# A change to a kernel

A Trainium2 kernel in raw Bass. Each change is traced through the code before it is run; then its result is given, and at the end why.

## The inputs

From the reference program:

~~~python
kernel_name = 'mk_conv_seq_d2_conv_nchw128_4f1c5e'
~~~

The reference program's inputs, by name, type and shape:

~~~text
x: float32 [4, 128, 64, 64]
L0_conv_norm_w: float32 [128]
L0_conv_norm_b: float32 [128]
L0_conv_qkv_w: float32 [384, 128]
L0_conv_qkv_b: float32 [384]
L0_conv_proj_w: float32 [128, 128]
L0_conv_proj_b: float32 [128]
L1_conv_w1: float32 [128, 128, 3, 3]
L1_conv_g1: float32 [128]
L1_conv_b1: float32 [128]
L1_conv_w_off: float32 [18, 128, 3, 3]
L1_conv_b_off: float32 [18]
L1_conv_w2: float32 [128, 128, 3, 3]
L1_conv_g2: float32 [128]
L1_conv_b2: float32 [128]
~~~

## The kernel

This version passes the check below. Parts that the changes do not touch are left out, as marked.

~~~python
import concourse.bass as bass
from concourse import mybir
from contextlib import ExitStack
F32 = mybir.dt.float32
F16 = mybir.dt.float16
I32 = mybir.dt.int32
ALU = mybir.AluOpType
ACT = mybir.ActivationFunctionType
AX = mybir.AxisListType
B, C, HH, WW = 4, 128, 64, 64
N = HH * WW
NG_SIZE = C // 32
EPS = 1e-5
NCH = N // 512
SBQ = 256
NSB = N // SBQ
UPS = 8
GPS = N // 256
LAG = 3
PSCALE = 2.0 ** 14
TAPS = 9
NOFF = 2 * TAPS
WIN = 6
BLOCKS = WIN // 2
UNITS = 3 * BLOCKS
REACH = float(WIN // 2 - 1)
SHIFTS = (HH + WIN - 1) // WIN
GAP = WIN * (SHIFTS + 1)
HALF_TILES = 16
XT_WINDOWS = 2 * HALF_TILES + WIN - 1
ROWS = 2 * WIN * SHIFTS + (B - 1) * (HH + GAP) + GAP + 32 + XT_WINDOWS
TOP = WIN // 2
OPEN = 32
W_QKV, W_PROJ = 0, 3 * C
W_1 = W_PROJ + C
W_2 = W_1 + TAPS * C
W_OFF = W_2 + TAPS * C
W_MM = W_OFF + TAPS * NOFF
V_NW, V_NB, V_BQ, V_BK, V_BV, V_BP, V_G1, V_B1, V_G2, V_B2 = range(W_MM, W_MM + 10)
W_BOFF = W_MM + 10
W_ALL = W_BOFF + NOFF
K_ID, K_GRP, K_ONE, K_YC = 0, 128, 256, 384
K_JH = K_YC + TAPS
K_YI = K_JH + WIN
K_ALL = K_YI + WW
GN_STEPS = 9
L1_VAR1, L1_AB1, L1_MAX, L1_GT, L1_FLAG, L1_VAR2, L1_AB2 = 2, 5, 9, 11, 14, 16, 19
def build(nc, x, weights, consts, out):
    x1_dram = nc.dram_tensor("x1_scratch", [B, C, N], F32, kind="Internal").ap()
    xt_dram = nc.dram_tensor("xt_scratch", [ROWS * WW, 2 * C], F16, kind="Internal").ap()
# ... lines 51 to 53 left out
    with ctx:
        def sem(name):
            return ctx.enter_context(nc.semaphore(name))
        def sb_in(scope, name, shape, dt):
            return scope.enter_context(nc.sbuf_tensor(name, shape, dt))
        WF = sb_in(ctx, "weights_f32", [128, W_ALL], F32)
        WH = sb_in(ctx, "weights_hi", [128, W_MM], F16)
        WL = sb_in(ctx, "weights_lo", [128, W_MM], F16)
        CN = sb_in(ctx, "constants", [128, K_ALL], F32)
        OW1 = sb_in(ctx, "offset_w_hi_lo", [128, TAPS, 2 * NOFF], F16)
        OW2 = sb_in(ctx, "offset_w_hi_zero", [128, TAPS, 2 * NOFF], F16)
        SM = sb_in(ctx, "small", [128, 64], F32)
        ZT = sb_in(ctx, "zeros_f16", [128, 768], F16)
        CNT = sb_in(ctx, "pass_counts", [1, 2], I32)
        ident = CN[:, K_ID:K_ID + 128]
        l0 = ExitStack()
        XIN = sb_in(l0, "x_image", [128, N], F32)
# ... lines 71 to 78 left out
        P = sb_in(l0, "probs", [128, 2, 2, N], F32)
# ... lines 80 to 83 left out
        XR = sb_in(l0, "x_residual", [128, 2, SBQ], F32)
        XO = sb_in(l0, "x1_out", [128, 2, SBQ], F32)
        NM = sb_in(l0, "neg_max", [128, 2, 2, 4], F32)
        NMF = sb_in(l0, "neg_max_row", [128, 2, 2, 1], F32)
        LS = sb_in(l0, "chunk_sums", [128, 2, 2, 4], F32)
        AL = sb_in(l0, "chunk_rescale", [128, 2, 2, 4], F32)
        BE = sb_in(l0, "chunk_factor", [128, 2, 2, 4], F32)
        TS = sb_in(l0, "sum_scratch", [128, 2, 2, 6], F32)
        GATE = sb_in(l0, "pool_gate", [128, 4], F32)
        ST6 = sb_in(l0, "gn_stats", [128, NCH, 6], F32)
        l0.close()
        l1 = ExitStack()
        Y = sb_in(l1, "y1_then_z", [128, B, N], F32)
        OFF = sb_in(l1, "offsets", [128, B * 32, NOFF], F32)
        PY = sb_in(l1, "sample_cols", [128, B * 32, TAPS], F32)
        BS = sb_in(l1, "bn_stats", [128, B * NCH, 6], F32)
        XS = sb_in(l1, "xt_stage", [128, 2, 4, 2 * C], F16)
        l1a = ExitStack()
        XC = sb_in(l1a, "x1_rows", [128, 4, 512], F32)
        PDh = sb_in(l1a, "padded_hi", [128, HH + 2, WW + 2], F16)
        PDl = sb_in(l1a, "padded_lo", [128, HH + 2, WW + 2], F16)
        HT = sb_in(l1a, "h1_rows", [128, 4, 512], F32)
        OE = sb_in(l1a, "offset_rows", [128, 2, 512], F32)
        OR = sb_in(l1a, "offset_parts", [128, B * 32, 2 * NOFF], F32)
        l1a.close()
        l1b = ExitStack()
        XT = sb_in(l1b, "xt_windows", [128, 2, 2, (XT_WINDOWS + 1) // 2, 2 * C], F16)
        HX = sb_in(l1b, "row_hats", [128, 2, HALF_TILES * TAPS, WIN], F32)
        DD = sb_in(l1b, "col_distance", [128, 2, TAPS, WW], F32)
        HY = sb_in(l1b, "col_hats", [128, 2, TAPS, WW], F32)
        SS = sb_in(l1b, "interp", [128, 2, TAPS, WIN, WW], F32)
        STh = sb_in(l1b, "interpT_hi", [128, 3, 384], F16)
        STl = sb_in(l1b, "interpT_lo", [128, 3, 384], F16)
        SOh = sb_in(l1b, "sampled_hi", [128, 3, 384], F16)
        SOl = sb_in(l1b, "sampled_lo", [128, 3, 384], F16)
        l1b.close()
        l1c = ExitStack()
        FX = sb_in(l1c, "final", [128, 4 * B, N // 4], F32)
        l1c.close()
        l1.close()
        PS = ctx.enter_context(nc.psum_tensor("psum", [128, 8, 512], F32))
        s_w = sem("weights_loaded")
        s_k = sem("constants_loaded")
        s_zf = sem("zero_rows_stored")
        s_open = sem("opened")
        s_set = sem("setup_steps")
        s_wh = sem("weights_hi_ready")
        s_ws = sem("weights_ready")
        s_bp = sem("bias_product")
        s_pz = sem("pool_cleared")
        s_x = sem("image_loaded")
        s_xr = [sem(f"residual_loaded{i}") for i in range(2)]
        s_xo = [sem(f"x1_stored{i}") for i in range(2)]
        s_xc = [sem(f"rows_loaded{i}") for i in range(4)]
        s_xs = [sem(f"xt_stored{i}") for i in range(2)]
        s_ld = [sem(f"windows_loaded{i}") for i in range(2)]
        s_fx = [sem(f"final_loaded{i}") for i in range(B)]
        s_fo = sem("final_stored")
        names = dict(
            gn="gn_steps", gp="gn_product", rs="gn_rstd", h32="h_affine", hh="h_hi_ready", hl="h_lo_ready",
            qkv="qkv_product", evh="qkv_hi_ready", evl="qkv_lo_ready",
            S="scores", mx="chunk_max", exp="chunk_exp", nm="row_max", al="rescale", bc="sum_steps",
            be="factor", pp="probs_scaled", T="probs_transposed", hi="probsT_hi_ready", lo="probsT_lo_ready",
            av="values", oh="attn_hi_ready", ol="attn_lo_ready", pj="projected", x1="x1_ready",
            chi="rows_hi_ready", clo="rows_lo_ready", cv="conv1", ye="y1_ready", bs="y1_stats",
            hA="h1_ready", hp="h1_split", of="offset_conv", oe="offset_rows_ready", ot="offset_transposed",
            oc="offset_copied", xt="h1_transposed", xth="h1T_hi_ready", xe="h1T_ready",
            hd="row_distance", hb="row_abs", hx="row_hats_ready", pq="interp_part_ready", dd="distance_ready", ab="distance_abs", hy="col_hat_ready", pr="interp_ready",
            tt="interp_transposed", th="interpT_hi_ready", tl="interpT_lo_ready", mm="sampled",
            xh="sampled_hi_ready", xl="sampled_lo_ready", c2="conv2", z="z_added", dsh="shift_steps",
            l1="bn_steps", l1p="bn_rstd", fl="flag_product", fz="z_cleared", fr="final_sum", fa="final_relu")
        s = {k: sem(v) for k, v in names.items()}
        def after(eng, key, count):
            eng.wait_ge(s[key], count + OPEN)
        def stored(eng, slot_sem, n):
            eng.wait_ge(slot_sem, n * 16 + OPEN)
        def vec(i):
            return WF[:, i:i + 1]
        block = ctx.enter_context(nc.Block())
        def product(eng, key, hid, q, tl, half, par, dx):
            after(eng, "hx", hid + 1)
            after(eng, "hy", q + 1)
            after(eng, "tt", (q - 1) * UNITS)
            hy = HY[:, par, 3 * dx:3 * dx + 3, None, :].to_broadcast([128, 3, WIN, WW])
            hx = HX[:, half, bass.ds(tl * TAPS + 3 * dx, 3), :].rearrange("p k j -> p (k j)")
            eng.tensor_tensor(SS[:, par, 3 * dx:3 * dx + 3, :, :], hy, hx[:, :, None].to_broadcast([128, 3 * WIN, WW]),
                              ALU.mult).then_inc(s[key], 1)
        @block.sync
        def _(sp):
# ... lines 173 to 177 left out
            for i in range(B + 1):
                r0 = i * (HH + GAP)
                dst = xt_dram[r0 * WW:(r0 + GAP) * WW, :].rearrange("(p a b) c -> p a (b c)", p=128, b=3)
                sp.dma_start(dst, ZT[:, None, :].to_broadcast([128, GAP * WW // 384, 768])).then_inc(s_zf, 16)
            def superblocks(b):
                with sp.Fori(0, NSB // 2) as t:
                    for par in range(2):
                        after(sp, "x1", b * NSB + t * 2 + (par - 1))
                        sp.dma_start(XR[:, par, :], x[b, :, bass.ds(t * (2 * SBQ) + par * SBQ, SBQ)]).then_inc(s_xr[par], 16)
                    for par in range(2):
                        after(sp, "x1", b * NSB + t * 2 + (par + 1))
                        sp.dma_start(x1_dram[b, :, bass.ds(t * (2 * SBQ) + par * SBQ, SBQ)], XO[:, par, :]).then_inc(s_xo[par], 16)
            with sp.Fori(0, B - 1) as b:
                after(sp, "hl", (b + 1) * NCH)
                sp.dma_start(XIN[:, :], x[b + 1]).then_inc(s_x, 16)
                superblocks(b)
            superblocks(B - 1)
            for par in range(2):
                stored(sp, s_xo[par], B * NSB // 2)
            with sp.Fori(0, B) as b:
                for rb in range(NCH):
                    after(sp, "clo", b * NCH + (rb - 3))
                    sp.dma_start(XC[:, rb % 4, :], x1_dram[b, :, 512 * rb:512 * rb + 512]).then_inc(s_xc[rb % 4], 16)
            with sp.Fori(0, B) as b:
                for rb in range(NCH):
                    after(sp, "xe", b * NCH + (rb + 1))
                    row = b * (HH + GAP) + (GAP + 8 * rb)
                    sp.dma_start(xt_dram[bass.ds(row * WW, 8 * WW), :].rearrange("(t p) c -> p t c", p=128),
                                 XS[:, rb % 2, :, :]).then_inc(s_xs[rb % 2], 16)
            for i in range(2):
                stored(sp, s_xs[i], B * NCH // 2)
            sp.wait_ge(s_zf, 16 * (B + 1))
            after(sp, "l1", L1_FLAG)
            npass = sp.value_load(CNT[0:1, 0:1], min_val=1, max_val=2 * SHIFTS + 1)
            first = sp.value_load(CNT[0:1, 1:2], min_val=0, max_val=SHIFTS)
            with sp.Fori(0, npass) as n:
                with sp.Fori(0, B) as b:
                    for half in range(2):
                        row = (n + first) * WIN + b * (HH + GAP) + (GAP - TOP + 32 * half - WIN * SHIFTS)
                        after(sp, "z", n * 128 + b * 32 + (half - 1) * HALF_TILES)
                        for odd in range(2):
                            for w0, w1 in ((0, 10), (10, XT_WINDOWS // 2 + 1 - odd)):
                                src = xt_dram[bass.ds((row + (odd + 2 * w0)) * WW, (w1 - w0) * 128), :]
                                sp.dma_start(XT[:, half, odd, w0:w1, :],
                                             src.rearrange("(w p) c -> p w c", p=128)).then_inc(s_ld[half], 16)
            for i in range(4 * B):
                if i == 0:
                    after(sp, "z", npass * 128 - HALF_TILES)
                if i == 4:
                    after(sp, "z", npass * 128)
                sp.dma_start(FX[:, i, :], x1_dram[i // 4, :, 1024 * (i % 4):1024 * (i % 4) + 1024]).then_inc(s_fx[i // 4], 16)
            for i in range(4 * B):
                after(sp, "fa", i + 1)
                sp.dma_start(out[i // 4, :, 1024 * (i % 4):1024 * (i % 4) + 1024], FX[:, i, :]).then_inc(s_fo, 16)
            sp.wait_ge(s_fo, 4 * B * 16)
        @block.gpsimd
        def _(po):
            for k in s:
                po.sem_inc(s[k], OPEN)
            for k in s_xo + s_xs:
                po.sem_inc(k, OPEN)
            po.sem_inc(s_open, 1)
            po.memset(ZT[:, :], 0.0).then_inc(s_pz, 1)
            po.memset(OW2[:, :, :], 0.0).then_inc(s_pz, 1)
            po.memset(SM[:, 0:1], -0.5).then_inc(s_pz, 1)
            po.memset(SM[:, 1:2], 1.0).then_inc(s_pz, 1)
            po.wait_ge(s_pz, 4)
            with po.Fori(0, B) as b:
                after(po, "gn", b * GN_STEPS + 6)
                po.tensor_tensor(SM[:, 8:9], SM[:, 7:8], SM[:, 0:1], ALU.pow).then_inc(s["rs"], 1)
                with po.Fori(0, NSB // 2) as t:
                    for par in range(2):
                        for i in range(2):
# ... lines 251 to 255 left out
                                pj = P[:, par, i, 1024 * j:1024 * j + 1024]
                                po.tensor_scalar(pj, pj, BE[:, par, i, j:j + 1], PSCALE, ALU.mult, ALU.mult).then_inc(s["pp"], 1)
            after(po, "x1", B * NSB)
            after(po, "pj", B * NSB)
            po.memset(OE[:, :, :], 0.0)
            for t in (PDh, PDl):
                po.memset(t[:, 0, :], 0.0)
                po.memset(t[:, HH + 1, :], 0.0)
                po.memset(t[:, 1:HH + 1, 0:1], 0.0)
                po.memset(t[:, 1:HH + 1, WW + 1:WW + 2], 0.0).then_inc(s_pz, 1)
            after(po, "l1", L1_VAR1)
            po.tensor_tensor(SM[:, 12:13], SM[:, 11:12], SM[:, 0:1], ALU.pow).then_inc(s["l1p"], 1)
            after(po, "hA", B * NCH)
            for b in range(B):
                po.memset(Y[:, b, :], 0.0).then_inc(s["fz"], 1)
            after(po, "l1", L1_FLAG)
            npass = po.value_load(CNT[0:1, 0:1], min_val=1, max_val=2 * SHIFTS + 1)
            def distance(q, tile, par):
                after(po, "hy", q - 1)
                py = PY[:, bass.ds(tile, 1), :].rearrange("p a k -> p (a k)")
                po.tensor_tensor(DD[:, par, :, :], CN[:, K_YI:K_YI + WW][:, None, :].to_broadcast([128, TAPS, WW]),
                                 py[:, :, None].to_broadcast([128, TAPS, WW]), ALU.subtract).then_inc(s["dd"], 1)
            def products(hid, q, tl, half, par):
                for dx in (1, 2):
                    product(po, "pq", hid, q, tl, half, par, dx)
            def row_distance(half, t0):
                po.tensor_tensor(HX[:, half, :, :].rearrange("p (t k) j -> p t k j", k=TAPS),
                                 CN[:, K_JH:K_JH + WIN][:, None, None, :].to_broadcast([128, HALF_TILES, TAPS, WIN]),
                                 OFF[:, bass.ds(t0, HALF_TILES), 0:TAPS][:, :, :, None].to_broadcast([128, HALF_TILES, TAPS, WIN]),
                                 ALU.subtract).then_inc(s["hd"], 1)
            with po.Fori(0, npass) as n:
                after(po, "pr", n * 128)
                row_distance(0, 0)
                distance(n * 128, 0, 0)
                distance(n * 128 + 1, 1, 1)
                def half_tiles(b, half, last):
                    hid, t0 = n * (2 * B) + b * 2 + half, b * 32 + half * HALF_TILES
                    q0 = n * 128 + t0
                    with po.Fori(0, HALF_TILES // 2 - 1) as u:
                        for par in range(2):
                            tl = u * 2 + par
# ... lines 297 to 310 left out
        def _(act):
            act.wait_ge(s_open, 1)
            act.wait_ge(s_set, 1)
            act.activation(WH[:, :], WF[:, 0:W_MM], ACT.Copy).then_inc(s_wh, 1)
            def unit(b, sb, par, k, older, scores, late, values):
                if late:
                    par_, sb_ = (par, sb) if k else (1 - par, sb - 1)
                    i, j = divmod((k - 1) % UPS, 4)
                    U = b * (NSB * UPS) + sb * UPS + (k - 1)
# ... lines 320 to 324 left out
                    if j == 3:
                        V = b * (2 * NSB) + sb_ * 2 + i
# ... lines 327 to 329 left out
                if values is not None:
                    back, g0 = values
                    for g in (g0, g0 + 1):
                        G = b * (NSB * GPS) + (sb - back) * GPS + g
                        after(act, "T", G + 1)
                        after(act, "av", G - 3)
                        act.activation(PTh[:, g % 4, :], PS[:, 4 + g % 2, :], ACT.Copy).then_inc(s["hi"], 1)
                    if g0 == 2 and older is not None:
                        attn_out(b, sb - 2, par)
            def attn_out(b, sb, par):
                after(act, "av", b * (NSB * GPS) + sb * GPS + GPS)
                act.activation(Oh[:, par, :], PS[:, 6 + par, 0:SBQ], ACT.Copy, scale=1.0 / PSCALE).then_inc(s["oh"], 1)
            def h_hi(b, c):
                if c == 0:
                    after(act, "qkv", b * 3 * NCH)
                after(act, "h32", b * NCH + (c + 1))
                act.activation(HNh[:, 512 * c:512 * c + 512], XIN[:, 512 * c:512 * c + 512], ACT.Copy).then_inc(s["hh"], 1)
            for c in range(NCH):
                h_hi(0, c)
            def image(b, more):
                after(act, "av", b * NSB * GPS)
                for u in range(3 * NCH):
# ... lines 352 to 354 left out
                    if kind == 2:
                        act.activation(dst, PS[:, u % 8, :], ACT.Copy).then_inc(s["evh"], 1)
                    else:
                        bias = SM[:, 2:3] if kind == 0 else vec(V_BK)
                        act.activation(dst, PS[:, u % 8, :], ACT.Identity, bias=bias).then_inc(s["evh"], 1)
                schedule(act, b, unit, next_norm(more, hi=lambda c: h_hi(b + 1, c)))
                attn_out(b, NSB - 1, (NSB - 1) % 2)
# ... lines 362 to 367 left out
            def conv1_out(m, bank):
                after(act, "cv", m + 1)
                act.activation(Y[:, :, :].rearrange("p b n -> p (b n)")[:, bass.ds(m * 512, 512)], PS[:, bank, :],
                               ACT.Copy).then_inc(s["ye"], 1)
            def conv1_image(b, first):
                for rb in range(NCH):
                    act.wait_ge(s_xc[rb % 4], (b * 2 + (rb // 4 + 1)) * 16)
                    after(act, "cv", b * NCH + (min(rb + 2, NCH) - NCH))
                    act.activation(PDh[:, 1 + 8 * rb:9 + 8 * rb, 1:WW + 1],
                                   XC[:, rb % 4, :].rearrange("p (r w) -> p r w", w=WW), ACT.Copy).then_inc(s["chi"], 1)
                    if rb >= 2 or not first:
                        conv1_out(b * NCH + (rb - 2), (rb - 2) % 4)
            conv1_image(0, True)
            with act.Fori(1, B) as b:
                conv1_image(b, False)
            for m in (B * NCH - 2, B * NCH - 1):
                conv1_out(m, m % 4)
            after(act, "l1", L1_AB1)
            after(act, "ye", B * NCH)
            def h1_staged(m, par):
                after(act, "xt", m + 1)
                act.wait_ge(s_xs[par], (m - par) * 8 + OPEN)
                src = PS[:, 4 + par, :].rearrange("p (t c) -> p t c", c=C)
                act.activation(XS[:, par, :, 0:C], src, ACT.Copy).then_inc(s["xth"], 1)
            def offset_rows(m, par):
                after(act, "of", m + 1)
                after(act, "ot", m - 1)
                act.activation(OE[0:2 * NOFF, par, :], PS[0:2 * NOFF, par, :], ACT.Copy).then_inc(s["oe"], 1)
            def offset_pixels(m, par):
                after(act, "ot", m + 1)
                src = PS[:, 2 + par, :].rearrange("p (t k) -> p t k", t=4)[:, :, 0:2 * NOFF]
                act.activation(OR[:, bass.ds(m * 4, 4), :], src, ACT.Copy).then_inc(s["oc"], 1)
            def offset_image(b, rbs, first):
                for rb in rbs:
                    n = b * NCH + rb
                    if rb < NCH:
                        after(act, "hp", n - 3)
                        after(act, "xt", n - 3)
                        ys = Y[:, bass.ds(b, 1), 512 * rb:512 * rb + 512].rearrange("p a n -> p (a n)")
                        act.activation(HT[:, rb % 4, :], ys, ACT.Relu, scale=SM[:, 13:14], bias=SM[:, 15:16]).then_inc(s["hA"], 1)
                    if rb < NCH + 2 and (rb >= 2 or not first):
                        h1_staged(n - 2, rb % 2)
                    if rb < NCH + 3 and (rb >= 3 or not first):
                        offset_rows(n - 3, (rb + 1) % 2)
                    if rb >= 4 or not first:
                        offset_pixels(n - 4, rb % 2)
            offset_image(0, range(NCH), True)
            with act.Fori(1, B) as b:
                offset_image(b, range(NCH), False)
            offset_image(B - 1, range(NCH, NCH + 4), False)
            after(act, "l1", L1_FLAG)
            after(act, "xe", B * NCH)
            npass = act.value_load(CNT[0:1, 0:1], min_val=1, max_val=2 * SHIFTS + 1)
            def sampled(q, dx):
                after(act, "mm", q * UNITS + (BLOCKS * dx + BLOCKS))
                after(act, "c2", q * 3 + (dx - 2))
                act.activation(SOh[:, dx, :], PS[:, 3 + dx, 0:384], ACT.Copy).then_inc(s["xh"], 1)
            def col_abs(q, par):
                after(act, "dd", q + 1)
                act.activation(DD[:, par, :, :], DD[:, par, :, :], ACT.Abs).then_inc(s["ab"], 1)
            def col_hat(q, par):
                after(act, "ab", q + 1)
                after(act, "pr", q - 1)
                after(act, "pq", q * 2 - 2)
                act.activation(HY[:, par, :, :], DD[:, par, :, :], ACT.Relu, scale=-1.0, bias=1.0).then_inc(s["hy"], 1)
            def row_abs(hid, half):
                after(act, "hd", hid + 1)
                act.activation(HX[:, half, :, :], HX[:, half, :, :], ACT.Abs, bias=SM[:, 31:32]).then_inc(s["hb"], 1)
            def row_hat(hid, half):
                after(act, "hb", hid + 1)
                act.activation(HX[:, half, :, :], HX[:, half, :, :], ACT.Relu, scale=-1.0, bias=1.0).then_inc(s["hx"], 1)
            with act.Fori(0, npass) as n:
                after(act, "dsh", n + B * NCH)
                row_abs(n * (2 * B), 0)
# ... lines 442 to 444 left out
                def tile(b, half, q, tl, par, cur, prev, nxt):
                    for v in range(UNITS):
                        if cur:
                            after(act, "tt", q * UNITS + (v + 1))
                            after(act, "mm", q * UNITS + (v - 2))
                            act.activation(STh[:, v % 3, :], PS[:, v % 3, 0:384], ACT.Copy).then_inc(s["th"], 1)
                        if nxt and v == 0:
                            col_abs(q + 1, 1 - par)
# ... lines 453 to 466 left out
        def _(ve):
            step = [0]
            def link(ins):
                step[0] += 1
                ins.then_inc(s_set, 1)
                ve.wait_ge(s_set, step[0])
# ... lines 473 to 487 left out
            def beta(b, sb, par, i):
                V = b * (2 * NSB) + sb * 2 + i
                after(ve, "al", V + 1)
                t = TS[:, par, i, :]
                ve.tensor_tensor(t[:, 0:4], AL[:, par, i, :], LS[:, par, i, :], ALU.mult).then_inc(s["bc"], 1)
                after(ve, "bc", V * 3 + 1)
                ve.reduce_sum(t[:, 4:5], t[:, 0:4], AX.X).then_inc(s["bc"], 1)
                after(ve, "bc", V * 3 + 2)
                ve.reciprocal(t[:, 5:6], t[:, 4:5]).then_inc(s["bc"], 1)
                after(ve, "bc", V * 3 + 3)
                ve.tensor_scalar(BE[:, par, i, :], AL[:, par, i, :], t[:, 5:6], None, ALU.mult).then_inc(s["be"], 1)
            def attn_out(b, sb, par):
                after(ve, "oh", b * NSB + sb + 1)
                ve.scalar_tensor_tensor(Ol[:, par, :], PS[:, 6 + par, 0:SBQ], 1.0 / PSCALE, Oh[:, par, :],
                                        ALU.mult, ALU.subtract).then_inc(s["ol"], 1)
            def x1_out(b, sb, half_sb, par):
                after(ve, "pj", b * NSB + sb + 1)
                ve.wait_ge(s_xr[par], (b * (NSB // 2) + half_sb + 1) * 16)
                stored(ve, s_xo[par], b * (NSB // 2) + half_sb)
                ve.scalar_tensor_tensor(XO[:, par, :], PS[:, 6 + par, SBQ:2 * SBQ], SM[:, 3:4], XR[:, par, :],
                                        ALU.add, ALU.add).then_inc(s["x1"], 1)
            def unit(b, sb, par, k, older, scores, late, values):
                if scores:
                    i, j = divmod(k, 4)
                    U = b * (NSB * UPS) + sb * UPS + k
# ... lines 513 to 518 left out
                if values is not None:
                    back, g0 = values
                    for g in (g0, g0 + 1):
                        G = b * (NSB * GPS) + (sb - back) * GPS + g
                        after(ve, "hi", G + 1)
                        ve.tensor_tensor(PTl[:, g % 4, :], PS[:, 4 + g % 2, :], PTh[:, g % 4, :], ALU.subtract).then_inc(s["lo"], 1)
                        if g == g0:
                            row_factors(b, sb, par, k, late)
# ... lines 527 to 532 left out
            def row_factors(b, sb, par, k, late):
                if late and k == 4:
                    beta(b, sb, par, 0)
                elif late and k == 0:
                    beta(b, sb - 1, 1 - par, 1)
            def gn_stats(b, c):
                if c == 0:
                    ve.wait_ge(s_x, b * 16 + 16)
                ins = ve.bn_stats(ST6[:, c, :], XIN[:, 512 * c:512 * c + 512])
                if c == NCH - 1:
                    ins.then_inc(s["gn"], 1)
            def gn_channel(b):
                g0 = b * GN_STEPS
                after(ve, "gn", g0 + 1)
                ve.tensor_copy(SM[:, 40:41], ST6[:, NCH - 1, 1:2])
                ve.bn_aggr(SM[:, 4:6], ST6[:, :, :].rearrange("p a b -> p (a b)")).then_inc(s["gn"], 1)
                after(ve, "gn", g0 + 2)
                ve.scalar_tensor_tensor(SM[:, 5:6], SM[:, 4:5], SM[:, 4:5], SM[:, 5:6], ALU.mult, ALU.add).then_inc(s["gn"], 1)
            def gn_group(b):
                g0 = b * GN_STEPS
                after(ve, "gp", b + 1)
                ve.tensor_copy(SM[:, 9:11], PS[:, 0, 0:2]).then_inc(s["gn"], 1)
                after(ve, "gn", g0 + 4)
                ve.scalar_tensor_tensor(SM[:, 6:7], SM[:, 9:10], SM[:, 9:10], SM[:, 10:11], ALU.mult, ALU.subtract).then_inc(s["gn"], 1)
                after(ve, "gn", g0 + 5)
                ve.tensor_scalar(SM[:, 7:8], SM[:, 6:7], -1.0, EPS, ALU.mult, ALU.add).then_inc(s["gn"], 1)
            def gn_affine(b):
                g0 = b * GN_STEPS
                after(ve, "rs", b + 1)
                ve.tensor_tensor(SM[:, 16:17], SM[:, 8:9], vec(V_NW), ALU.mult).then_inc(s["gn"], 1)
                after(ve, "gn", g0 + 7)
                ve.tensor_tensor(SM[:, 17:18], SM[:, 9:10], SM[:, 16:17], ALU.mult).then_inc(s["gn"], 1)
                after(ve, "gn", g0 + 8)
                ve.tensor_tensor(SM[:, 18:19], vec(V_NB), SM[:, 17:18], ALU.subtract).then_inc(s["gn"], 1)
                after(ve, "gn", g0 + 9)
            def h_affine(b, c):
                xc = XIN[:, 512 * c:512 * c + 512]
                ve.tensor_scalar(xc, xc, SM[:, 16:17], SM[:, 18:19], ALU.mult, ALU.add).then_inc(s["h32"], 1)
            def h_lo(b, c):
                after(ve, "hh", b * NCH + (c + 1))
                sl = slice(512 * c, 512 * c + 512)
                ve.tensor_tensor(HNl[:, sl], XIN[:, sl], HNh[:, sl], ALU.subtract).then_inc(s["hl"], 1)
            for c in range(NCH):
                gn_stats(0, c)
# ... lines 577 to 584 left out
            def image(b, more):
                for u in range(3 * NCH):
# ... lines 587 to 590 left out
                    if kind == 2:
                        ve.tensor_tensor(lo[:, sl], PS[:, u % 8, :], hi[:, sl], ALU.subtract).then_inc(s["evl"], 1)
                    else:
                        bias = SM[:, 2:3] if kind == 0 else vec(V_BK)
                        ve.scalar_tensor_tensor(lo[:, sl], PS[:, u % 8, :], bias, hi[:, sl], ALU.add, ALU.subtract).then_inc(s["evl"], 1)
                schedule(ve, b, unit, next_norm(more, stats=lambda c: gn_stats(b + 1, c), channel=lambda: gn_channel(b + 1),
                                                group=lambda: gn_group(b + 1), affine=lambda: gn_affine(b + 1),
# ... lines 598 to 604 left out
            def conv1_stats(m, bank):
                after(ve, "ye", m + 1)
                bs = BS[:, bass.ds(m, 1), :].rearrange("p a n -> p (a n)")
                ve.bn_stats(bs, PS[:, bank, :]).then_inc(s["bs"], 1)
            def conv1_image(b, first):
                for rb in range(NCH):
                    after(ve, "chi", b * NCH + (rb + 1))
                    w = (slice(None), slice(1 + 8 * rb, 9 + 8 * rb), slice(1, WW + 1))
                    ve.tensor_tensor(PDl[w], XC[:, rb % 4, :].rearrange("p (r w) -> p r w", w=WW), PDh[w],
                                     ALU.subtract).then_inc(s["clo"], 1)
                    if rb >= 2 or not first:
                        conv1_stats(b * NCH + (rb - 2), (rb - 2) % 4)
# ... lines 617 to 622 left out
            def l1(ins):
                lstep[0] += 1
                ins.then_inc(s["l1"], 1)
                after(ve, "l1", lstep[0])
            def norm(var_at, v0, gam, bet, sem_n):
                l1(ve.bn_aggr(SM[:, v0:v0 + 2], BS[:, :, :].rearrange("p a b -> p (a b)")))
                l1(ve.tensor_scalar(SM[:, v0 + 1:v0 + 2], SM[:, v0 + 1:v0 + 2], EPS, None, ALU.add))
                assert lstep[0] == var_at
                after(ve, "l1p", sem_n)
                l1(ve.tensor_tensor(SM[:, v0 + 3:v0 + 4], SM[:, v0 + 2:v0 + 3], gam, ALU.mult))
                l1(ve.tensor_tensor(SM[:, v0 + 4:v0 + 5], SM[:, v0:v0 + 1], SM[:, v0 + 3:v0 + 4], ALU.mult))
                l1(ve.tensor_tensor(SM[:, v0 + 5:v0 + 6], bet, SM[:, v0 + 4:v0 + 5], ALU.subtract))
            after(ve, "bs", B * NCH)
            norm(L1_VAR1, 10, vec(V_G1), vec(V_B1), 1)
            assert lstep[0] == L1_AB1
            def h1_split(b, rbs, first):
                for rb in rbs:
                    n = b * NCH + rb
                    if rb < NCH:
                        after(ve, "hA", n + 1)
                        after(ve, "of", b * NCH + (min(rb + 2, NCH) - NCH))
                        w = (slice(None), slice(1 + 8 * rb, 9 + 8 * rb), slice(1, WW + 1))
                        ht = HT[:, rb % 4, :].rearrange("p (r w) -> p r w", w=WW)
                        ve.tensor_copy(PDh[w], ht).then_inc(s["dsh"], 1)
                        after(ve, "dsh", n + 1)
                        ve.tensor_tensor(PDl[w], ht, PDh[w], ALU.subtract).then_inc(s["hp"], 1)
                    if rb >= 2 or not first:
                        after(ve, "xth", n - 1)
                        src = PS[:, 4 + rb % 2, :].rearrange("p (t c) -> p t c", c=C)
                        xs = XS[:, rb % 2, :, :]
                        ve.tensor_tensor(xs[:, :, C:2 * C], src, xs[:, :, 0:C], ALU.subtract).then_inc(s["xe"], 1)
            h1_split(0, range(NCH), True)
            with ve.Fori(1, B) as b:
                h1_split(b, range(NCH), False)
            h1_split(B - 1, range(NCH, NCH + 2), False)
            after(ve, "oc", B * NCH)
            boff = WF[:, W_BOFF:W_BOFF + NOFF][:, None, :].to_broadcast([128, B * 32, NOFF])
            l1(ve.tensor_tensor(OFF[:, :, :], OR[:, :, 0:NOFF], OR[:, :, NOFF:2 * NOFF], ALU.add))
            l1(ve.tensor_tensor(OFF[:, :, :], OFF[:, :, :], boff, ALU.add))
            yc = CN[:, K_YC:K_YC + TAPS][:, None, :].to_broadcast([128, B * 32, TAPS])
            l1(ve.tensor_tensor(PY[:, :, :], OFF[:, :, TAPS:NOFF], yc, ALU.add))
            l1(ve.tensor_reduce(SM[:, 28:29], OFF[:, :, 0:TAPS], AX.XY, ALU.max, apply_absolute_value=True))
            assert lstep[0] == L1_MAX
            after(ve, "fl", 1)
            l1(ve.tensor_reduce(SM[0:1, 29:30], PS[0:1, 6, 0:128], AX.X, ALU.max))
            l1(ve.tensor_scalar(SM[0:1, 30:31], SM[0:1, 29:30], REACH, None, ALU.is_gt))
            assert lstep[0] == L1_GT
# ... lines 670 to 676 left out
            def sampled_lo(q, dx):
                after(ve, "xh", q * 3 + (dx + 1))
                ve.tensor_tensor(SOl[:, dx, :], PS[:, 3 + dx, 0:384], SOh[:, dx, :], ALU.subtract).then_inc(s["xl"], 1)
            yflat = Y[:, :, :].rearrange("p b n -> p (b n)")
            with ve.Fori(0, npass) as n:
                def z_stats(chunk, tiles):
                    after(ve, "z", n * 128 + tiles)
                    bs = BS[:, bass.ds(chunk, 1), :].rearrange("p a n -> p (a n)")
                    ve.bn_stats(bs, yflat[:, bass.ds(chunk * 512, 512)]).then_inc(s["bs"], 1)
                def tile(b, half, q, tl, par, cur, prev, nxt):
                    t0 = b * 32 + half * HALF_TILES
                    c0 = b * NCH + half * (NCH // 2)
                    for v in range(UNITS):
                        if cur:
                            after(ve, "th", q * UNITS + (v + 1))
                            ve.tensor_tensor(STl[:, v % 3, :], PS[:, v % 3, 0:384], STh[:, v % 3, :],
                                             ALU.subtract).then_inc(s["tl"], 1)
                        if prev and v == 2:
                            sampled_lo(q - 1, 2)
# ... lines 696 to 726 left out
        def _(pe):
            def three(dst, lh, ll, rh, rl, start, stop):
                pe.matmul(dst, lh, rh, start=start, stop=False)
                pe.matmul(dst, lh, rl, start=False, stop=False)
                return pe.matmul(dst, ll, rh, start=False, stop=stop)
# ... lines 732 to 736 left out
            def project(b, sb, par):
                after(pe, "ol", b * NSB + sb + 1)
                wp = slice(W_PROJ, W_PROJ + C)
                three(PS[:, 6 + par, SBQ:2 * SBQ], WH[:, wp], WL[:, wp], Oh[:, par, :], Ol[:, par, :], True, True).then_inc(s["pj"], 1)
            def values(b, sb, par, g):
                G = b * (NSB * GPS) + sb * GPS + g
                after(pe, "lo", G + 1)
                if g == 0:
                    after(pe, "x1", b * NSB + sb - 1)
                for mm in range(2):
                    m = slice(256 * g + 128 * mm, 256 * g + 128 * mm + 128)
                    r = slice(256 * mm, 256 * mm + 256)
                    last = three(PS[:, 6 + par, 0:SBQ], Vh[:, m], Vl[:, m], PTh[:, g % 4, r], PTl[:, g % 4, r],
                                 g == 0 and mm == 0, g == GPS - 1 and mm == 1)
                last.then_inc(s["av"], 1)
            def transposes(b, sb, par, g):
                G = b * (NSB * GPS) + sb * GPS + g
                if g % 4 == 0:
                    after(pe, "pp", b * (NSB * UPS) + sb * UPS + (4 + g // 4 + 1))
                after(pe, "lo", G - 1)
                for mm in range(2):
                    for i in range(2):
                        m = 256 * g + 128 * mm
                        last = pe.transpose(PS[:, 4 + g % 2, 256 * mm + 128 * i:256 * mm + 128 * i + 128],
                                            P[:, par, i, m:m + 128], ident)
                last.then_inc(s["T"], 1)
            def unit(b, sb, par, k, older, scores, late, vals):
                if scores:
                    i, j = divmod(k, 4)
                    U = b * (NSB * UPS) + sb * UPS + k
                    after(pe, "exp", U - 1)
                    qs = bass.ds(sb * SBQ + 128 * i, 128)
                    for e in range(2):
                        dst = PS[:, 2 * (k % 2) + e, :]
                        ks = slice(1024 * j + 512 * e, 1024 * j + 512 * e + 512)
                        last = three(dst, Qh[:, qs], Ql[:, qs], Kh[:, ks], Kl[:, ks], True, True)
                    last.then_inc(s["S"], 1)
                if vals is not None:
                    back, g0 = vals
# ... lines 776 to 783 left out
            def group_means(b):
                after(pe, "exp", b * NSB * UPS)
                after(pe, "gn", b * GN_STEPS + 3)
                pe.matmul(PS[:, 0, 0:2], CN[:, K_GRP:K_GRP + 128], SM[:, 4:6], start=True, stop=True).then_inc(s["gp"], 1)
            group_means(0)
            def image(b, more):
                after(pe, "gn", b * GN_STEPS + 4)
                for u in range(3 * NCH):
# ... lines 792 to 804 left out
                    else:
                        w = slice(2 * C, 3 * C)
                        for i in range(4):
                            m = slice(512 * c + 128 * i, 512 * c + 128 * i + 128)
                            last = three(PS[:, u % 8, 128 * i:128 * i + 128], HNh[:, m], HNl[:, m], WH[:, w], WL[:, w], True, True)
                    last.then_inc(s["qkv"], 1)
                after(pe, "evl", (b + 1) * (3 * NCH))
                schedule(pe, b, unit, next_norm(more, means=lambda: group_means(b + 1)))
                for g in (GPS - 2, GPS - 1):
                    values(b, NSB - 1, (NSB - 1) % 2, g)
                project(b, NSB - 1, (NSB - 1) % 2)
            with pe.Fori(0, B - 1) as b:
                image(b, True)
            image(B - 1, False)
            after(pe, "x1", B * NSB)
            with pe.Fori(0, B) as b:
                for rb in range(NCH):
                    after(pe, "clo", b * NCH + min(rb + 2, NCH))
                    after(pe, "ye", b * NCH + (rb - 3))
                    after(pe, "bs", b * NCH + (rb - 3))
                    for k in range(TAPS):
                        dx, dy = divmod(k, 3)
                        w = slice(W_1 + k * C, W_1 + k * C + C)
                        win = (slice(None), slice(8 * rb + dx, 8 * rb + dx + 8), slice(dy, dy + WW))
                        last = three(PS[:, rb % 4, :].rearrange("p (r w) -> p r w", w=WW), WH[:, w], WL[:, w], PDh[win], PDl[win], k == 0, k == TAPS - 1)
                    last.then_inc(s["cv"], 1)
            after(pe, "ye", B * NCH)
            after(pe, "bs", B * NCH)
            def offset_image(b, rbs, first):
                for rb in rbs:
                    n = b * NCH + rb
                    if rb < NCH:
                        after(pe, "hA", n + 1)
                        after(pe, "xe", n - 1)
                        for t in range(4):
                            tt = slice(128 * t, 128 * t + 128)
                            last = pe.transpose(PS[:, 4 + rb % 2, tt], HT[:, rb % 4, tt], ident)
                        last.then_inc(s["xt"], 1)
                        after(pe, "hp", b * NCH + min(rb + 2, NCH))
                        after(pe, "oe", n - 1)
                        dst = PS[0:2 * NOFF, rb % 2, :].rearrange("p (r w) -> p r w", w=WW)
                        for k in range(TAPS):
                            dx, dy = divmod(k, 3)
                            win = (slice(None), slice(8 * rb + dx, 8 * rb + dx + 8), slice(dy, dy + WW))
                            pe.matmul(dst, OW1[:, k, :], PDh[win], start=k == 0, stop=False)
                            last = pe.matmul(dst, OW2[:, k, :], PDl[win], start=False, stop=k == TAPS - 1)
                        last.then_inc(s["of"], 1)
                    if rb >= 2 or not first:
                        after(pe, "oe", n - 1)
                        after(pe, "oc", n - 3)
                        for t in range(4):
                            tt = slice(128 * t, 128 * t + 128)
                            last = pe.transpose(PS[:, 2 + rb % 2, tt], OE[:, rb % 2, tt], ident)
                        last.then_inc(s["ot"], 1)
            offset_image(0, range(NCH), True)
            with pe.Fori(1, B) as b:
                offset_image(b, range(NCH), False)
            offset_image(B - 1, range(NCH, NCH + 2), False)
            after(pe, "l1", L1_MAX)
            pe.transpose(PS[0:1, 6, 0:128], SM[:, 28:29], ident).then_inc(s["fl"], 1)
            after(pe, "l1", L1_GT)
            pe.matmul(PS[:, 7, 0:1], CN[0:1, K_ONE:K_ONE + 128], SM[0:1, 30:31], start=True, stop=True).then_inc(s["fl"], 1)
            after(pe, "l1", L1_FLAG)
            npass = pe.value_load(CNT[0:1, 0:1], min_val=1, max_val=2 * SHIFTS + 1)
            def tr(q, par, v):
                dx, jb = divmod(v, BLOCKS)
                if v == 0:
                    after(pe, "pr", q + 1)
                elif jb == 0:
                    after(pe, "pq", q * 2 + dx)
                after(pe, "tl", q * UNITS + (v - 2))
                for dy in range(3):
                    last = pe.transpose(PS[:, v % 3, 128 * dy:128 * dy + 128],
                                        SS[:, par, 3 * dx + dy, 2 * jb:2 * jb + 2, :].rearrange("p j y -> p (j y)"), ident)
                last.then_inc(s["tt"], 1)
            def sample(q, tl, half, v):
                dx, jb = divmod(v, BLOCKS)
                after(pe, "tl", q * UNITS + (v + 1))
                if jb == 0:
                    after(pe, "xl", q * 3 + (dx - 2))
                w = bass.ds(tl + (dx // 2 + jb), 1)
                xh = XT[:, half, dx % 2, w, 0:C].rearrange("p a c -> p (a c)")
                xl = XT[:, half, dx % 2, w, C:2 * C].rearrange("p a c -> p (a c)")
                three(PS[:, 3 + dx, 0:384], xh, xl, STh[:, v % 3, :], STl[:, v % 3, :], jb == 0, jb == BLOCKS - 1).then_inc(s["mm"], 1)
            def conv2(q, par, dx):
                after(pe, "xl", q * 3 + (dx + 1))
                if dx == 0:
                    after(pe, "z", q - 1)
                for dy in range(3):
                    k = 3 * dx + dy
                    w = slice(W_2 + k * C, W_2 + k * C + C)
                    c = slice(128 * dy, 128 * dy + 128)
                    last = three(PS[:, 6 + par, 0:128], WH[:, w], WL[:, w], SOh[:, dx, c], SOl[:, dx, c], k == 0, k == TAPS - 1)
                last.then_inc(s["c2"], 1)
            with pe.Fori(0, npass) as n:
                def tile(b, half, q, tl, par, cur, prev, nxt):
# ... lines 901 to 915 left out
SEAM = 2
def halves(eng, half_tiles):
    with eng.Fori(0, B - 1) as b:
        half_tiles(b, 0, False)
        half_tiles(b, 1, False)
    half_tiles(B - 1, 0, False)
    half_tiles(B - 1, 1, True)
def half_images(eng, n, tile):
    tile(0, 0, n * 128, 0, 0, True, False, True)
    def half_tiles(b, half, last):
        q0 = n * 128 + b * 32 + half * HALF_TILES
        with eng.Fori(0, HALF_TILES // 2 - 1) as u:
            for par in (1, 0):
                tl = u * 2 + (2 - par)
                tile(b, half, q0 + tl, tl, par, True, True, True)
        tile(b, half, q0 + (HALF_TILES - 1), HALF_TILES - 1, 1, True, True, False if last else SEAM)
        if last:
            tile(b, half, q0 + HALF_TILES, HALF_TILES, 0, False, SEAM, False)
        else:
            tile(b + half, 1 - half, q0 + HALF_TILES, 0, 0, True, SEAM, True)
# ... lines 936 to 947 left out
        for name, first in (("h32", 5), ("hi", 6), ("lo", 7)):
# ... lines 949 to 953 left out
    def step(sb, par, older, static=None):
        for k in range(UPS):
            back = 1 if k >= LAG else 2
            g0 = 2 * ((k - LAG) % UPS)
            has = static is None or 0 <= static - back < NSB
            scores = static is None or static < NSB
            late = static is None or 0 < static * UPS + k <= NSB * UPS
            if scores or has or late:
                unit(b, sb, par, k, older, scores, late, (back, g0) if has else None)
            if static is not None:
                extra(static, k)
# ... lines 965 to 967 left out
        for par in range(2):
# ... lines 969 to 971 left out
def kernel(**inputs):
# ... lines 973 to 976 left out
    def taps(w):
        return w.reshape(w.shape[0], C, TAPS).transpose(1, 2, 0).reshape(C, -1)
# ... lines 979 to 993 left out
    aps = {k: nc.dram_tensor(k, v.shape, F32, kind="ExternalInput").ap() for k, v in arrays.items()}
    out = nc.dram_tensor("out", (B, C, HH, WW), F32, kind="ExternalOutput").ap()
# ... lines 996 to 999 left out
~~~

## The check

Each version is built for the chip and then run in the instruction-level simulator with its race detector on. The run must end, and the outputs must be finite and agree with the reference within bounds. A version can fail by a data race, a semaphore race, a deadlock, NaN or inf, wrong values, a read of memory that it has not written, or a refusal by the build. The simulator fills memory that was never written with NaN and refuses most reads of bytes that still belong to an earlier tile. The race detector takes semaphore waits and drains, with what follows from them, as order. Queue order serves between TensorE's matmuls and transposes, except in the row-tile case below; on another engine it does not order a compute instruction's write after an earlier compute instruction's read, whatever the distance. It also counts as data races, when nothing orders them, two engines on one PSUM bank and 32-partition quadrant, reads included; two matmuls from different row tiles of one tiling mode into one bank and quadrant; and two Pool instructions in which different Q7 cores both read or both write the same 16 partitions, the cores being counted from each operand's start partition. A wait on an engine's compute instruction covers its earlier compute instructions. Most reads of SBUF or PSUM bytes last written under another tensor's name are refused, padding included.

## Change 1, to the kernel above

~~~diff
--- before.py
+++ after.py
@@ -104,6 +104,7 @@
         PDl = sb_in(l1a, "padded_lo", [128, HH + 2, WW + 2], F16)
         HT = sb_in(l1a, "h1_rows", [128, 4, 512], F32)
         OE = sb_in(l1a, "offset_rows", [128, 2, 512], F32)
+        HC = sb_in(l1a, "h1_packed", [128, 2, 2, 512], F16)
         OR = sb_in(l1a, "offset_parts", [128, B * 32, 2 * NOFF], F32)
         l1a.close()
         l1b = ExitStack()
@@ -136,6 +137,7 @@
         s_xo = [sem(f"x1_stored{i}") for i in range(2)]
         s_xc = [sem(f"rows_loaded{i}") for i in range(4)]
         s_xs = [sem(f"xt_stored{i}") for i in range(2)]
+        s_tr = [sem(f"h1_transposed{i}") for i in range(2)]
         s_ld = [sem(f"windows_loaded{i}") for i in range(2)]
         s_fx = [sem(f"final_loaded{i}") for i in range(B)]
         s_fo = sem("final_stored")
@@ -147,7 +149,7 @@
             av="values", oh="attn_hi_ready", ol="attn_lo_ready", pj="projected", x1="x1_ready",
             chi="rows_hi_ready", clo="rows_lo_ready", cv="conv1", ye="y1_ready", bs="y1_stats",
             hA="h1_ready", hp="h1_split", of="offset_conv", oe="offset_rows_ready", ot="offset_transposed",
-            oc="offset_copied", xt="h1_transposed", xth="h1T_hi_ready", xe="h1T_ready",
+            oc="offset_copied", hc="h1_packed_ready",
             hd="row_distance", hb="row_abs", hx="row_hats_ready", pq="interp_part_ready", dd="distance_ready", ab="distance_abs", hy="col_hat_ready", pr="interp_ready",
             tt="interp_transposed", th="interpT_hi_ready", tl="interpT_lo_ready", mm="sampled",
             xh="sampled_hi_ready", xl="sampled_lo_ready", c2="conv2", z="z_added", dsh="shift_steps",
@@ -200,10 +202,15 @@
                     sp.dma_start(XC[:, rb % 4, :], x1_dram[b, :, 512 * rb:512 * rb + 512]).then_inc(s_xc[rb % 4], 16)
             with sp.Fori(0, B) as b:
                 for rb in range(NCH):
-                    after(sp, "xe", b * NCH + (rb + 1))
+                    par = rb % 2
+                    stored(sp, s_xs[par], b * (NCH // 2) + rb // 2)
+                    for e in range(2):
+                        after(sp, "hc", (b * NCH + rb) * 2 + (e + 1))
+                        sp.dma_start_transpose(XS[:, par, :, e * C:e * C + C], HC[:, par, e, :]).then_inc(s_tr[par], 16)
+                    sp.wait_ge(s_tr[par], (b * (NCH // 2) + (rb // 2 + 1)) * 32 + OPEN)
                     row = b * (HH + GAP) + (GAP + 8 * rb)
                     sp.dma_start(xt_dram[bass.ds(row * WW, 8 * WW), :].rearrange("(t p) c -> p t c", p=128),
-                                 XS[:, rb % 2, :, :]).then_inc(s_xs[rb % 2], 16)
+                                 XS[:, par, :, :]).then_inc(s_xs[par], 16)
             for i in range(2):
                 stored(sp, s_xs[i], B * NCH // 2)
             sp.wait_ge(s_zf, 16 * (B + 1))
@@ -234,7 +241,7 @@
         def _(po):
             for k in s:
                 po.sem_inc(s[k], OPEN)
-            for k in s_xo + s_xs:
+            for k in s_xo + s_xs + s_tr:
                 po.sem_inc(k, OPEN)
             po.sem_inc(s_open, 1)
             po.memset(ZT[:, :], 0.0).then_inc(s_pz, 1)
@@ -265,7 +272,15 @@
                 po.memset(t[:, 1:HH + 1, WW + 1:WW + 2], 0.0).then_inc(s_pz, 1)
             after(po, "l1", L1_VAR1)
             po.tensor_tensor(SM[:, 12:13], SM[:, 11:12], SM[:, 0:1], ALU.pow).then_inc(s["l1p"], 1)
-            after(po, "hA", B * NCH)
+            with po.Fori(0, B) as b:
+                for rb in range(NCH):
+                    n = b * NCH + rb
+                    w = (slice(None), slice(1 + 8 * rb, 9 + 8 * rb), slice(1, WW + 1))
+                    after(po, "hp", n + 1)
+                    po.wait_ge(s_tr[rb % 2], (b * (NCH // 2) + rb // 2) * 32 + OPEN)
+                    for e, src in enumerate((PDh, PDl)):
+                        dst = HC[:, rb % 2, e, :].rearrange("p (r w) -> p r w", w=WW)
+                        po.tensor_copy(dst, src[w]).then_inc(s["hc"], 1)
             for b in range(B):
                 po.memset(Y[:, b, :], 0.0).then_inc(s["fz"], 1)
             after(po, "l1", L1_FLAG)
@@ -384,11 +399,6 @@
                 conv1_out(m, m % 4)
             after(act, "l1", L1_AB1)
             after(act, "ye", B * NCH)
-            def h1_staged(m, par):
-                after(act, "xt", m + 1)
-                act.wait_ge(s_xs[par], (m - par) * 8 + OPEN)
-                src = PS[:, 4 + par, :].rearrange("p (t c) -> p t c", c=C)
-                act.activation(XS[:, par, :, 0:C], src, ACT.Copy).then_inc(s["xth"], 1)
             def offset_rows(m, par):
                 after(act, "of", m + 1)
                 after(act, "ot", m - 1)
@@ -402,11 +412,8 @@
                     n = b * NCH + rb
                     if rb < NCH:
                         after(act, "hp", n - 3)
-                        after(act, "xt", n - 3)
                         ys = Y[:, bass.ds(b, 1), 512 * rb:512 * rb + 512].rearrange("p a n -> p (a n)")
                         act.activation(HT[:, rb % 4, :], ys, ACT.Relu, scale=SM[:, 13:14], bias=SM[:, 15:16]).then_inc(s["hA"], 1)
-                    if rb < NCH + 2 and (rb >= 2 or not first):
-                        h1_staged(n - 2, rb % 2)
                     if rb < NCH + 3 and (rb >= 3 or not first):
                         offset_rows(n - 3, (rb + 1) % 2)
                     if rb >= 4 or not first:
@@ -416,7 +423,6 @@
                 offset_image(b, range(NCH), False)
             offset_image(B - 1, range(NCH, NCH + 4), False)
             after(act, "l1", L1_FLAG)
-            after(act, "xe", B * NCH)
             npass = act.value_load(CNT[0:1, 0:1], min_val=1, max_val=2 * SHIFTS + 1)
             def sampled(q, dx):
                 after(act, "mm", q * UNITS + (BLOCKS * dx + BLOCKS))
@@ -643,18 +649,13 @@
                         after(ve, "of", b * NCH + (min(rb + 2, NCH) - NCH))
                         w = (slice(None), slice(1 + 8 * rb, 9 + 8 * rb), slice(1, WW + 1))
                         ht = HT[:, rb % 4, :].rearrange("p (r w) -> p r w", w=WW)
+                        after(ve, "hc", n * 2 - (2 * NCH - 2))
                         ve.tensor_copy(PDh[w], ht).then_inc(s["dsh"], 1)
                         after(ve, "dsh", n + 1)
                         ve.tensor_tensor(PDl[w], ht, PDh[w], ALU.subtract).then_inc(s["hp"], 1)
-                    if rb >= 2 or not first:
-                        after(ve, "xth", n - 1)
-                        src = PS[:, 4 + rb % 2, :].rearrange("p (t c) -> p t c", c=C)
-                        xs = XS[:, rb % 2, :, :]
-                        ve.tensor_tensor(xs[:, :, C:2 * C], src, xs[:, :, 0:C], ALU.subtract).then_inc(s["xe"], 1)
             h1_split(0, range(NCH), True)
             with ve.Fori(1, B) as b:
                 h1_split(b, range(NCH), False)
-            h1_split(B - 1, range(NCH, NCH + 2), False)
             after(ve, "oc", B * NCH)
             boff = WF[:, W_BOFF:W_BOFF + NOFF][:, None, :].to_broadcast([128, B * 32, NOFF])
             l1(ve.tensor_tensor(OFF[:, :, :], OR[:, :, 0:NOFF], OR[:, :, NOFF:2 * NOFF], ALU.add))
@@ -834,12 +835,6 @@
                 for rb in rbs:
                     n = b * NCH + rb
                     if rb < NCH:
-                        after(pe, "hA", n + 1)
-                        after(pe, "xe", n - 1)
-                        for t in range(4):
-                            tt = slice(128 * t, 128 * t + 128)
-                            last = pe.transpose(PS[:, 4 + rb % 2, tt], HT[:, rb % 4, tt], ident)
-                        last.then_inc(s["xt"], 1)
                         after(pe, "hp", b * NCH + min(rb + 2, NCH))
                         after(pe, "oe", n - 1)
                         dst = PS[0:2 * NOFF, rb % 2, :].rearrange("p (r w) -> p r w", w=WW)
~~~

### Trace

1. The hunks in order.
- `HC`, [128, 2, 2, 512] F16, goes into scope `l1a` between `OE` and `OR`.
- Semaphores `s_tr[0..1]` are added. Keys `xt`, `xth`, `xe` leave and `hc` enters.
- SP waits for the old `XS` store and for `hc`, transposes `HC` halves into `XS` by DMA, waits `s_tr`, then stores `XS`.
- Pool opens `s_tr` by OPEN. It copies `PDh`/`PDl` windows to `HC`, in place of its wait `hA >= B * NCH`.
- ACT loses `h1_staged`, its `xt` wait and its final `xe` wait.
- DVE gains an `hc` wait before rewriting `PDh` and loses the low half of `XS`.
- PE loses the transposes into banks 4 and 5 with their `hA` and `xe` waits.

2. Space. Outer tensors: WF 12024, WH and WL 11912, CN 1852, OW1 and OW2 1296, SM 256, ZT 1536, CNT 8, which is 28884 bytes. Scope l1: Y 65536, OFF 9216, PY 4608, BS 768, XS 4096, which is 84224. Scope l1a: XC 8192, PDh and PDl 17424, HT 8192, OE 4096, HC 4096, OR 18432, which is 60432. The sum is 173540, far below about 208 KiB. There is ample room.

3. Is the DMA transpose legal? It is issued from SP, the dtype is 2-byte, the destination is SBUF, there are 128 partitions, and a 256-byte half row keeps 32-byte alignment. The Trainium skill's DMA page asks for HWDGE, an SBUF destination, 2-byte data and a partition count that is a multiple of 16; all hold. Only one stream transposes, so the crossbar corruption case does not arise. The source is [128, 512] and the destination [128, 4, 128]: element (p, t, c) should be h1[c, 128t+p], the same as the old four PE transposes. The Trainium skill does not say how the builder checks the 3-D output shape; a small doubt stays.

4. Values. Formerly hi = fp16(h) and lo = fp16(h - hi), taken after the transpose. Now `ve.tensor_copy(PDh[w], ht)` and the subtract produce the same pair before it. Columns 0:C hold hi (e=0) and C:2C hold lo (e=1), as `sample` expects.

5. Does Pool read finished windows? For n=0 it waits `hp >= 1`, which DVE increments on the `PDl` subtract, itself after `dsh >= 1` for `PDh`. n=31 waits `hp >= 32`. The window excludes the border columns. All operands start at partition 0, so each Q7 core stays on its own partitions.

6. Does DVE overwrite a window too soon? For n=8, rb=0, the wait is `hc >= 16 - 14 = 2`: both copies of n=0. For n=31 it is 48, the copies through n=23. For n=0 the threshold is -14+32=18, already met after the opening. The line `after(ve, "hc", n * 2 - (2 * NCH - 2))` closes this exactly.

7. Is `HC` reused too early inside the loop? Pool at n=0 and n=1 waits s_tr >= 32, the opening value. At n=2 it waits s_tr[0] >= 32+32, which is both transposes of n=0. At n=31 (b=3, rb=7) it waits s_tr[1] >= (12+3)*32+32, the transposes through n=29. SP issues the pair for n+2 only after its own full wait of (b*4+rb//2+1)*32, so partial counts from later DMAs cannot meet an earlier threshold. The Pool loop guards itself.

8. `XS` reuse: `stored(sp, s_xs[par], b * 4 + rb // 2)` waits for every earlier store of the slot, and the `s_tr` wait precedes the new store. Both directions hold. Cycle check: Pool needs `hp` and older `s_tr`; SP needs `hc` and older stores; DVE needs `hc` of the previous image. No cycle appears.

9. `HT` and `Y`. ACT rewrites `HT` slot n%4 after `hp >= n-3`, which covers the only remaining reader, DVE. Pool's memset of `Y` follows `hp >= 32`; DVE's instruction 32 had waited `hA >= 32`, so ACT's reads of `Y` are done. The lost `hA` wait is replaced.

10. The removed `xe` waits also ended phase l1a. What now orders the last reads of `HC` before the l1b tensors that reuse its bytes? Offsets from the start of l1a: XC 0-8192, PDh to 16904, PDl to 25616, HT to 33808, OE to 37904, HC 37904-42000, OR to 60432. In l1b, XT takes 2*2*19*256*2 = 38912 bytes, so 0-38912. HX takes 2*144*6*4 = 13824 bytes, each half 6912: half 0 is 38912-45824. HC slot 0 is 37904-39952 and slot 1 is 39952-42000. Thus `HX[:, 0]` covers part of slot 0 and all of slot 1; a few tens of bytes of padding would not separate them.

11. Correction to the budget of step 10: it takes l1b as starting where l1a does, which follows from `l1a.close()` before `l1b` allocates. The overlap stands.

12. XT first. SP writes it after its own wait on s_tr[1] for n=31 and s_tr[0] for n=30, so the XT overlap is ordered.

13. HX next. Its first writer is Pool: `row_distance(0, 0)` in pass 0, after `after(po, "pr", n * 128)`, which at n=0 is only the opening value. Before that come `after(po, "l1", L1_FLAG)` and the Y memsets. The last readers of HC are the DMA transposes of n=30 (slot 0) and n=31 (slot 1), which finish at s_tr[0] and s_tr[1] = 16*32+32 = 544. Pool's highest waits are 15*32+32 = 512 on each. So Pool's own waits miss both last pairs.

14. Could `l1` carry the order? The flag chain runs through DVE: `oc >= 32`, from ACT's `offset_pixels`, from PE's `ot` and `of`, from `hp` and `oe`. DVE's largest `hc` wait is 48 and `hc` marks the Pool copy, not the DMA read. No printed DVE, ACT or PE line waits on `s_tr` or `s_xs`. SP waits for 544, but its next signals are the stores (`s_xs`, waited only by SP) and then `s_ld`, which follows `l1`. Pool waits on none of these before its first `HX` write. Lines 670 to 676, before the flag, are left out and unchanged by the diff, so they cannot name `s_tr`.

15. Queue order does not help: the reader is a DMA and the writer is Pool. The old code had no l1a reader on a DMA queue in this phase; its stores read `XS`, which lies outside both sub-scopes.

16. Ranking. The unordered pair is the DMA read of `HC` for n=30 and n=31 against Pool's write of `HX[:, 0]`. In time the DMA likely ends well earlier, so values would come out right, but a detector that works from waits should report it on every schedule. A builder refusal of the transpose's shape is the only earlier rival, and it is weakly supported. The forecast is a data race.

Verdict before the run: it fails with a data race (chance of passing: 8 in 100).

### Result

The version failed with a data race.

~~~text
RaceCondition: Single-core race (core 0)
WRITE(row_hats) without proper synchronization with prior op READ(h1_packed) that updates h1_transposed0 to 528, but this WRITE only waited on h1_transposed0 >= 512. The prior op is SDMA packets on HWDGE queue of SP (qSPDynamicHW) engines 0,1,2,3,4,5,6,7,8,9,10,11,12,13,14,15 (#261 on engine 0).
Prior Instruction I-423 :  SP DmaTransposeAnt wait:S[h1_packed_ready]>=R[SP_tmp_420] out=[dt.float16@xt_stage_set:[[2048, 128], [256, 4], [1, 128]]] in=[dt.float16@h1_packed_set:[[2048, 128], [1, 512]]] tile_src_rows=16 tile_src_cols=128  update:S[h1_transposed0]+=16
Current Instruction I-930 :  PL TensorTensor wait:S[interp_ready]>=R[Pool_tmp_927] out=[dt.float32@row_hats_set:[[1728, 128], [1, 864]]] in=[dt.float32@constants_set+393:[[463, 128], [0, 16], [0, 9], [1, 6]], dt.float32@offsets_set:[[2304, 128], [18, 16], [1, 9], [0, 6]]] op=AluOpType.subtract  update:S[row_distance]++1
~~~

## Trying a fix

Step 13 found it: `row_distance(0, 0)` writes HX[:, 0] over HC while Pool has waited only for 512. The message's 528 is the first of slot 0's last two transposes, and its second ends at 544; slot 1 has the same gap. Pool needs both counts at 544.

~~~diff
--- before.py
+++ after.py
@@ -284,4 +284,6 @@
             for b in range(B):
                 po.memset(Y[:, b, :], 0.0).then_inc(s["fz"], 1)
+            for i in range(2):
+                po.wait_ge(s_tr[i], B * (NCH // 2) * 32 + OPEN)
             after(po, "l1", L1_FLAG)
             npass = po.value_load(CNT[0:1, 0:1], min_val=1, max_val=2 * SHIFTS + 1)
~~~

Each slot takes 16 pairs of transposes, 32 counts a pair, above the opening 32: both new waits ask for 544, the final value, so no later increment can disturb them. SP needs only Pool copies already issued and its own stores, so no cycle forms. XT is ordered by SP's waits, and DD, HY and SS start beyond HC. The remaining risk is the element order of the 3-D transpose output, since the race stopped the run before the values were compared. Chance of passing: 87 in 100.

The patched version passed the check.

The pass confirms that waiting for 544 on both slots closes the gap, and that the transposed values agree with the reference, the doubt left in the forecast; the patched version was not run on a chip. It cures the fault: `HX[:, 0]` meets both `HC` slots, and both must be free. The wait on `s_tr[1]` alone would carry both, since SP issues the transposes of n=31 only after its own wait for `s_tr[0]` at 544; the wait on `s_tr[0]` adds no order beyond that. No other printed place needs mending.

## Why change 1 failed

A DMA's read of its source is ordered before a compute engine's write to those bytes if the write follows the DMA's full completion count, by the engine's own wait or through other waits; here Pool's write of `HX[:, 0]` followed it in neither way, and nothing else ordered the two. The rule comes from the Trainium skill's DMA page and from the check's rule that waits make order.

In the passing kernel the same `HX` write lay over `OR`, whose last reader, DVE, runs before the `l1` flag.

A chip has the same gap, so a late transpose could read hat values into `XS`; the intervening work makes that unlikely in time (not run).

The trace in hindsight. The forecast was right, and by the real cause. Steps 10, 13 and 14 decided it.

Step 10 is false in "2*144*6*4 = 13824 bytes, each half 6912" and "half 0 is 38912-45824". The product is 6912, each half is 3456, and half 0 ends at 42368. It still covers all of slot 1 and the end of slot 0, so the conclusion stands.

The doubt in step 3 about the transpose's output shape is settled: the build accepted it, and the patched version passed with it. Step 14 touched left-out lines: they cannot name `s_tr`, which is new, but its argument did not exclude a wait there on the older `s_xs`, which would have carried the order. The message settles that none did.

To carry over. When a DMA reads a scratch buffer, find every later tensor that reuses those bytes and check that each compute engine's first write to them is ordered after the last DMA's full count, by its own wait or through other waits. The reuse wait inside the loop need not cover the last DMAs.
